# Moving the clearing of the count table between engines, and reordering layer-1 row stores, loads and block steps

A Trainium2 kernel in raw Bass, reviewed for correctness before it was run.

## The reference

~~~python
import numpy as np
import jax
import jax.numpy as jnp
def _softmax(x, axis=-1):
    return jax.nn.softmax(x, axis=axis)
def _gelu(x):
    return jax.nn.gelu(x, approximate=True)
def _silu(x):
    return jax.nn.silu(x)
def _sigmoid(x):
    return jax.nn.sigmoid(x)
def _layernorm(x, axis=-1, eps=1e-05):
    m = jnp.mean(x, axis=axis, keepdims=True)
    v = jnp.var(x, axis=axis, keepdims=True)
    return (x - m) / jnp.sqrt(v + eps)
def _scatter_add(tgt, idx, src, axis=0):
    return tgt.at[idx].add(src)
def _segment_sum(src, seg, n):
    return jax.ops.segment_sum(src, seg, n)
kernel_name = 'mk_gnn_preln_d1_gnn_r8_5a63aa'
def setup_inputs(seed: int=0):
    np.random.seed(seed)
    _w = jnp.asarray
    def _rec_inputs():
        import jax
        import jax.numpy as jnp
        _gk = jax.random.key(seed)
        x = -0.000202 + 1 * jax.random.normal(jax.random.fold_in(_gk, 1), (6250, 128), jnp.float32)
        src = jax.random.randint(jax.random.fold_in(_gk, 2), (100000,), 0, 6250, jnp.int32)
        dst = jax.random.randint(jax.random.fold_in(_gk, 3), (100000,), 0, 6250, jnp.int32)
        _o = jnp.argsort(dst, stable=True)
        src = src[_o]
        dst = dst[_o]
        edge_attr_128 = -8.16379e-05 + 0.999858 * jax.random.normal(jax.random.fold_in(_gk, 12), (100000, 128), jnp.float32)
        return (x, src, dst, edge_attr_128)
    x, src, dst, edge_attr_128 = _rec_inputs()
    def _L0_gnn_setup():
        import jax, jax.numpy as jnp
        import numpy as np
        N_NODES = 6250
        N_EDGES = 100000
        D = 128
        RRELU_SLOPE = (1.0 / 8.0 + 1.0 / 3.0) / 2.0
        def _layer(h, edge_feats, src, dst, deg, iso, Wn, Ws, Wi, num_nodes):
            msg = (h[src] + edge_feats) @ Wn.T
            agg = jax.ops.segment_sum(msg, dst, num_segments=num_nodes)
            agg = agg / jnp.maximum(deg, 1.0)[:, None]
            self_msg = jnp.where(iso[:, None], h @ Wi.T, h @ Ws.T)
            x = agg + self_msg
            return jnp.where(x >= 0, x, RRELU_SLOPE * x)
        key = jax.random.key(seed)
        ks = jax.random.split(key, 10)
        s = 1.0 / np.sqrt(D)
        return {'node_feats': jax.random.normal(ks[0], (N_NODES, D), dtype=jnp.float32), 'edge_feats': jax.random.normal(ks[1], (N_EDGES, D), dtype=jnp.float32), 'src': jax.random.randint(ks[2], (N_EDGES,), 0, N_NODES, dtype=jnp.int32), 'dst': jax.random.randint(ks[3], (N_EDGES,), 0, N_NODES, dtype=jnp.int32), 'Wn0': jax.random.uniform(ks[4], (D, D), jnp.float32, -s, s), 'Ws0': jax.random.uniform(ks[5], (D, D), jnp.float32, -s, s), 'Wi0': jax.random.uniform(ks[6], (D, D), jnp.float32, -s, s), 'Wn1': jax.random.uniform(ks[7], (D, D), jnp.float32, -s, s), 'Ws1': jax.random.uniform(ks[8], (D, D), jnp.float32, -s, s), 'Wi1': jax.random.uniform(ks[9], (D, D), jnp.float32, -s, s)}
    _L0_gnn_all = _L0_gnn_setup()
    _L0_gnn_in = {k: v for k, v in _L0_gnn_all.items() if k in ('Wn0', 'Ws0', 'Wi0', 'Wn1', 'Ws1', 'Wi1')}
    del _L0_gnn_all
    return {'x': x, 'src': src, 'dst': dst, 'edge_attr_128': edge_attr_128, 'L0_gnn_Wn0': _L0_gnn_in['Wn0'], 'L0_gnn_Ws0': _L0_gnn_in['Ws0'], 'L0_gnn_Wi0': _L0_gnn_in['Wi0'], 'L0_gnn_Wn1': _L0_gnn_in['Wn1'], 'L0_gnn_Ws1': _L0_gnn_in['Ws1'], 'L0_gnn_Wi1': _L0_gnn_in['Wi1']}
def reference(x, src, dst, edge_attr_128, L0_gnn_Wn0, L0_gnn_Ws0, L0_gnn_Wi0, L0_gnn_Wn1, L0_gnn_Ws1, L0_gnn_Wi1):
    import jax
    import jax.numpy as jnp
    def _L0_gnn_ref(node_feats, edge_feats, src, dst, Wn0, Ws0, Wi0, Wn1, Ws1, Wi1):
        import jax, jax.numpy as jnp
        import numpy as np
        N_NODES = 6250
        N_EDGES = 100000
        D = 128
        RRELU_SLOPE = (1.0 / 8.0 + 1.0 / 3.0) / 2.0
        def _layer(h, edge_feats, src, dst, deg, iso, Wn, Ws, Wi, num_nodes):
            msg = (h[src] + edge_feats) @ Wn.T
            agg = jax.ops.segment_sum(msg, dst, num_segments=num_nodes)
            agg = agg / jnp.maximum(deg, 1.0)[:, None]
            self_msg = jnp.where(iso[:, None], h @ Wi.T, h @ Ws.T)
            x = agg + self_msg
            return jnp.where(x >= 0, x, RRELU_SLOPE * x)
        num_nodes = node_feats.shape[0]
        deg = jax.ops.segment_sum(jnp.ones(src.shape[0], dtype=node_feats.dtype), dst, num_segments=num_nodes)
        iso = deg == 0
        h = _layer(node_feats, edge_feats, src, dst, deg, iso, Wn0, Ws0, Wi0, num_nodes)
        h = _layer(h, edge_feats, src, dst, deg, iso, Wn1, Ws1, Wi1, num_nodes)
        return h
    h = jnp.maximum(_layernorm(x, axis=-1), 0.0)
    x = x + _L0_gnn_ref(h, edge_attr_128, src, dst, L0_gnn_Wn0, L0_gnn_Ws0, L0_gnn_Wi0, L0_gnn_Wn1, L0_gnn_Ws1, L0_gnn_Wi1)
    return x
_drawn_inputs = setup_inputs
def setup_inputs(seed=0):
    import zlib
    import numpy as np
    out = dict(_drawn_inputs(seed))
    spreads = {}
    factors = {}
    for name, (base, spread) in spreads.items():
        noise = np.random.default_rng([zlib.crc32(name.encode()), seed]).standard_normal(out[name].shape)
        drawn = base * np.exp(spread * noise) if base else spread * noise
        out[name] = jnp.asarray(drawn.astype(out[name].dtype))
    for name, factor in factors.items():
        out[name] = (out[name] * factor).astype(out[name].dtype)
    return out
~~~

## The kernel before

This version passed the check below.

Parts that the change does not touch are left out, as marked.

~~~python
import concourse.bass as bass
from concourse import mybir
from contextlib import ExitStack
def gnn_program(nc, x, src, dst, edge_attr, Wn0, Ws0, Wi0, Wn1, Ws1, Wi1, out):
    fp32 = mybir.dt.float32
    bf16 = mybir.dt.bfloat16
    i32 = mybir.dt.int32
    i16 = mybir.dt.int16
    ALU = mybir.AluOpType
    ACT = mybir.ActivationFunctionType
    AX = mybir.AxisListType
    ds = bass.ds
    P = 128
    NODES, D = x.shape
    EDGES = src.shape[0]
    W = 144
    WU = 128
    BLOCK = 256
    BLOCKS = -(-NODES // BLOCK)
    COLS = BLOCKS * BLOCK
    WINDOWS = -(-COLS // W)
    TABLE = WINDOWS * W
    TAIL_N = NODES - (BLOCKS - 1) * BLOCK
    NB = 5
    STEPS = BLOCKS // NB
    TILES = 2 * BLOCKS
    UNITS = 16
    CHUNKS = 14
    UNIT = P * CHUNKS
    SPAN = 4
    ALL_CHUNKS = UNITS * CHUNKS
    HALF = ALL_CHUNKS // 2
    CW = 14
    CODES = TILES * CW
    COUNTED = UNITS * UNIT
    SLOTS = 16
    QUADS = 4
    QS = SLOTS // QUADS
    GROUP = P * SLOTS
    FULL = (EDGES - COUNTED) // GROUP
    GROUPS = FULL + 1
    TAIL_P = (EDGES - COUNTED - FULL * GROUP) // SLOTS
    ROUNDS = UNITS // 2
    GATHERED = (GROUPS, GROUPS - ROUNDS)
    POSITIONS = (0, 2, 3)
    BUILT0 = ALL_CHUNKS
    BUILT = ROUNDS * SLOTS
    assert BUILT == P
    SLOPE = (1.0 / 8.0 + 1.0 / 3.0) / 2.0
    EPS = 1e-5
    FIRST_B = 8
    LAG = 3
    AT_END = [BLOCKS - 2, BLOCKS - 1, ROUNDS - LAG, ROUNDS - LAG + 1, FIRST_B - 1]
    BATCHES = ((0, 2), (2, 5))
# ... lines 55 to 66 left out
    with ctx:
        def sb(name, shape, dt=fp32):
            return ctx.enter_context(nc.sbuf_tensor(name, shape, dt))
        def pb(name, shape):
            return ctx.enter_context(nc.psum_tensor(name, shape, fp32))
        def sem(name):
            return ctx.enter_context(nc.semaphore(name))
        h_dram = [nc.dram_tensor(f"h{layer}_rows", (COLS, D), fp32, kind="Internal").ap() for layer in range(2)]
        h_rows = [h.rearrange("(b p j) d -> p b (j d)", p=P, j=2) for h in h_dram]
        count_dram = nc.dram_tensor("count_units", (UNITS, P, TILES * WU), bf16, kind="Internal").ap()
# ... lines 77 to 117 left out
        in_u_edge = u_edge[:, 2:CHUNKS, :].rearrange("p k d -> p (k d)")
        def nth(buffer, i, count=1):
            return buffer[:, i * BLOCK:(i + count) * BLOCK]
        end_mean = [nth(in_hot, i) for i in range(5)]
# ... lines 122 to 124 left out
        with ExitStack() as setup:
            def setup_sb(name, shape, dt=fp32):
                return setup.enter_context(nc.sbuf_tensor(name, shape, dt))
# ... lines 128 to 177 left out
        s_idx_pad = sem("s_idx_pad")
        s_dst = sem("s_dst")
        s_src = sem("s_src")
        s_chk = sem("s_chk")
        s_w = sem("s_w")
        s_ident0 = sem("s_ident0")
        s_ident = sem("s_ident")
        s_iota = sem("s_iota")
        s_zeroed = sem("s_zeroed")
        s_eps = sem("s_eps")
        s_ends_part = sem("s_ends_part")
        s_ends_t = sem("s_ends_t")
        s_ends_out = sem("s_ends_out")
        s_ends = sem("s_ends")
        s_bases = sem("s_bases")
        s_bases_t = sem("s_bases_t")
        s_chk_b = sem("s_chk_b")
        s_chk_part = sem("s_chk_part")
        s_chk_t = sem("s_chk_t")
# ... lines 197 to 248 left out
        s_mark = sem("s_mark")
        def mark(engine):
            engine.sem_inc(s_mark, 1)
        def general(engine):
# ... lines 253 to 277 left out
        IN_ROUNDS = 2 * LAG - 1 + 3 * (ROUNDS - LAG)
        assert IN_ROUNDS + len(AT_END) == BLOCKS
        KINDS = ((GROUPS, SLOTS, 1), (UNITS, CHUNKS, 0))
        X_LAYER = GROUPS * (WINDOWS - 1) + UNITS * WINDOWS
        PRODUCTS = (UNITS, UNITS + 3 * ROUNDS)
# ... lines 283 to 286 left out
        def _(sp):
# ... lines 288 to 303 left out
            def as_rows(buffer):
                return buffer[:, :, :].rearrange("p j d -> p (j d)")
            def load_rows(layer, b, last=False):
                sp.dma_start(as_rows(row_in), h_rows[layer][:, ds(b, 1), :].rearrange("p b n -> p (b n)")
                             ).then_inc(n_row_in[layer], 16)
# ... lines 309 to 313 left out
            def load_edges(q, g, n):
                at = slice(q * QS * D, (q + 1) * QS * D)
                to = edge[:, q * QS:(q + 1) * QS, :].rearrange("p k d -> p (k d)")
                sp.wait_ge(s_used, QUADS * n + (q + 1))
# ... lines 318 to 321 left out
            def store_block(layer, b, i, last=False):
                m = i + layer * BLOCKS
                sp.wait_ge(n_rows, m + 1)
                if layer and last:
                    sp.dma_start(out_tail, y_rows[0:TAIL_N // 2, :, :].rearrange("p j d -> p (j d)")
                                 ).then_inc(n_store, 16)
                elif layer:
                    sp.dma_start(out_full[:, ds(b, 1), :].rearrange("p b n -> p (b n)"), as_rows(y_rows)
                                 ).then_inc(n_store, 16)
                else:
                    sp.dma_start(h_rows[1][:, ds(b, 1), :].rearrange("p b n -> p (b n)"),
                                 x_sb[:, ds(b, 1), :].rearrange("p b n -> p (b n)")).then_inc(n_store, 16)
                if layer:
                    sp.wait_ge(n_store, 16 * m + 16)
            def unit_rows(u):
                sp.wait_ge(u_win, u + 1)
                sp.dma_start(u_edge[:, :, :].rearrange("p k d -> p (k d)"),
                             edge_unit[:, ds(u, 1), :].rearrange("p u n -> p (u n)")).then_inc(u_rows, 16)
            def counts_of(half):
                return count[:, half, :, :].rearrange("p t w -> p (t w)")
            def store_counts(u, half):
                sp.wait_ge(u_cnt_added, CHUNKS * u + (CHUNKS + 1))
                sp.dma_start(count_units[:, ds(u, 1), :].rearrange("p u n -> p (u n)"), counts_of(half)
                             ).then_inc(u_stored, 16)
            def load_counts(u, half, used=None):
                if used is not None:
                    sp.wait_ge(u_prod, used)
                sp.dma_start(counts_of(half), count_units[:, ds(u, 1), :].rearrange("p u n -> p (u n)")
                             ).then_inc(u_count[half], 16)
            def end_loads(layer):
                sp.wait_ge(s_used, QUADS * (sum(GATHERED[:layer + 1]) + 1))
# ... lines 353 to 363 left out
            def end_stores(layer):
                for i, b in enumerate(AT_END):
                    sp.wait_ge(n_rows, layer * BLOCKS + IN_ROUNDS + i + 1)
                    rows_out = end_x[:, 2 * i:2 * i + 2, :].rearrange("p k d -> p (k d)") if layer else x_sb[:, b, :]
                    if layer and b == BLOCKS - 1:
                        sp.dma_start(out_tail, rows_out[0:TAIL_N // 2, :]).then_inc(n_store, 16)
                    else:
                        sp.dma_start((out_full if layer else h_rows[1])[:, b, :], rows_out).then_inc(n_store, 16)
                sp.wait_ge(n_store, 16 * BLOCKS * (layer + 1))
            def round_(layer, j, first=None, last=False):
                steps = {4 * 0 + g: (b, i) for b, i, g in blocks_of(j, first)}
                order = [b for b, _, _ in blocks_of(j, first)]
                order.append(None if last else FIRST_B + 2 * j + 1)
                done = 0
                for gi in range(4):
                    for q in range(QUADS):
# ... lines 380 to 382 left out
                        if q == 2 and gi - 1 in steps:
                            b, i = steps[gi - 1]
                            done += 1
                            if not layer and order[done] is not None:
                                sp.wait_ge(n_rows, i + 1)
                                mark(sp)
                                load_rows(layer, order[done])
                            store_block(layer, b, i)
                            if layer and order[done] is not None:
                                load_rows(layer, order[done])
                    if not layer and gi in (0, 2):
                        u = 2 * j + gi // 2
                        if gi or first != 0:
                            store_counts(u - 1, 1 - gi // 2)
                        unit_rows(u)
            def round_1(j, first=None, last=False):
                blocks = blocks_1(j, first)
                for pos in range(3):
                    if pos - 1 in blocks:
                        b, i = blocks[pos - 1]
                        store_block(1, b, i)
                        mark(sp)
                        if pos in blocks:
                            load_rows(1, blocks[pos][0])
                        elif not last:
                            load_rows(1, FIRST_B + 2 * j + 1)
                    if pos == 0 and first != 0:
                        load_counts(2 * j + 1, 1, used=3 * j + UNITS)
                    if pos == 2 and not last:
                        load_counts(2 * j + 2, 0, used=3 * j + (UNITS + 2))
            sp.wait_ge(s_used, QUADS)
            for q in range(QUADS):
                load_edges(q, 0, 0)
            mixed_sp = general(sp)
            with sp.If(mixed_sp == 0):
                for layer in range(2):
# ... lines 419 to 433 left out
                    if not layer:
                        store_counts(UNITS - 1, 1)
                        sp.wait_ge(u_stored, 16 * UNITS)
                        load_counts(0, 0)
                    end_stores(layer)
                    if not layer:
                        load_counts(1, 1, used=UNITS)
            with sp.If(mixed_sp != 0):
# ... lines 442 to 457 left out
                for layer in range(2):
# ... lines 459 to 464 left out
                    store_block(layer, BLOCKS - 1, BLOCKS - 1, last=True)
                    sp.wait_ge(n_store, 16 * BLOCKS * (layer + 1))
        @block.gpsimd
        def _(pool):
# ... lines 469 to 473 left out
            pool.iota(bound[:, 1:GROUPS].rearrange("o (i k) -> o i k", k=2),
                      pattern=[[BLOCK, (GROUPS - 1) // 2], [0, 2]], base=(FIRST_B - 1) * BLOCK,
                      channel_multiplier=0, allow_small_or_imprecise_dtypes=True)
            pool.iota(bound[:, GROUPS:GROUPS + UNITS], pattern=[[BLOCK // 2, UNITS]], base=-3 * BLOCK // 2,
                      channel_multiplier=0, allow_small_or_imprecise_dtypes=True)
            pool.iota(iota[:, :], pattern=[[1, W]], base=0, channel_multiplier=0,
                      allow_small_or_imprecise_dtypes=True)
            pool.iota(iota_lane[:, :], pattern=[[1, P]], base=0, channel_multiplier=0,
                      allow_small_or_imprecise_dtypes=True)
            pool.iota(iota_code[:, :], pattern=[[1, CODES]], base=0, channel_multiplier=0,
                      allow_small_or_imprecise_dtypes=True).then_inc(s_iota, 1)
            pool.wait_ge(s_ident0, 1)
            pool.affine_select(out=ident[:, :], in_=ident[:, :], compare_op=ALU.not_equal, fill=1.0,
                               base=0, pattern=[[-1, P]], channel_multiplier=1).then_inc(s_ident, 1)
            pool.memset(sums[:, 1:3, :], 0.0)
            pool.memset(sums[:, 0, COLS:TABLE], 0.0)
            pool.memset(lane[:, ALL_CHUNKS + BUILT:], 0.0)
            pool.memset(code[:, ALL_CHUNKS + BUILT:], 0.0)
            pool.memset(count[:, 0, :, :], 0.0).then_inc(s_zeroed, 1)
            top = pool.to_reg(COLS - 1)
            def gather(layer, k, s_done):
                pool.indirect_dma_start(
                    out=gath[:, k, :], out_offset=None, in_=h_dram[layer][:, :],
                    in_offset=bass.IndirectOffsetOnAxis(ap=idx[:, k:k + 1], axis=0),
                    bounds_check=top, oob_is_err=False).then_inc(s_done, 16)
            def gather_groups(layer, groups):
                with pool.Fori(0, groups) as g:
                    for q in range(QUADS):
                        pool.wait_ge(s_idx, QUADS * g + (QUADS * GROUPS * layer + q + 1))
                        mark(pool)
                        for k in range(q * QS, (q + 1) * QS):
                            gather(layer, k, s_gath[q])
            pool.wait_ge(s_h0, 16 * STEPS)
            mixed_pool = None
            for layer in range(2):
                if layer:
                    pool.wait_ge(n_store, 16 * BLOCKS)
                    with pool.If(mixed_pool == 0):
                        gather_groups(layer, GATHERED[1])
# ... lines 513 to 525 left out
        def _(act):
# ... lines 527 to 552 left out
            def indices(q, g, n):
                act.wait_ge(s_used, QUADS * n + (q + 1))
                act.activation(idx[:, q * QS:(q + 1) * QS],
                               src_sb[:, ds(g, 1), q * QS:(q + 1) * QS].rearrange("p g k -> p (g k)"),
                               ACT.Copy).then_inc(s_idx, 1)
            def product_out(m, node=p_node, to=made[:, :]):
                act.wait_ge(n_prod, m + 1)
                act.activation(to, node, ACT.Copy).then_inc(n_made, 1)
            def part_of_h(layer, part, c):
                if part:
                    act.wait_ge(s_rest[part - 1], layer * STEPS + c + 1)
                act.activation(h_parts[:, part, 2 * NB * c:2 * NB * (c + 1), :].rearrange("p t d -> p (t d)"),
                               x_sb[:, NB * c:NB * (c + 1), :].rearrange("p b n -> p (b n)"),
                               ACT.Copy).then_inc(s_part[part], 1)
            def code_hots(c, half):
                act.wait_ge(u_cnt, c + 1)
                act.activation(code_hot[:, half, :], iota_code[:, :], ACT.Abs, bias=code[:, ds(c, 1)]).then_inc(u_gap, 1)
                act.wait_ge(u_gap, c + 1)
                act.activation(code_hot[:, half, :], code_hot[:, half, :], ACT.Relu, bias=1.0, scale=-1.0).then_inc(u_code, 1)
            def unit_step(u, s):
                if s < 7:
                    for h in range(2):
                        code_hots(CHUNKS * u + (2 * s + h + 2), h)
            def round_(layer, j, first=None):
                n0, m0 = layer * GROUPS, layer * BLOCKS
                outs = {g + 1: i for _, i, g in blocks_of(j, first)}
                for gi in range(4):
                    n = 4 * j + (3 + gi)
                    for q in range(QUADS):
                        indices(q, n, n + n0)
                        if not layer and (gi or first != 0):
                            unit_step(2 * j + (gi - 1) // 2, (gi - 1) % 2 * 4 + q)
                        if q == 1 and gi in outs:
                            product_out(outs[gi] + m0)
            def round_1(j, first=None, last=False):
                blocks = blocks_1(j, first)
                for pos, gi in enumerate(POSITIONS):
                    for q in range(QUADS):
                        indices(q, 4 * j + (3 + gi), 3 * j + (GROUPS + 3 + pos))
                        for h in range(2):
                            if pos == 0:
                                code_hots(SLOTS * j + (BUILT0 + 10 + 2 * q + h), h)
                            if pos == 2 and not last:
                                code_hots(SLOTS * j + (BUILT0 + SLOTS + 2 + 2 * q + h), h)
                        if q == 1 and pos - 1 in blocks:
                            product_out(blocks[pos - 1][1] + BLOCKS)
            act.wait_ge(s_src, 48)
            mixed_act = None
            for layer in range(2):
                n0, m0 = layer * GROUPS, layer * BLOCKS
                for q in range(QUADS):
                    indices(q, 0, n0)
                if not layer:
                    mixed_act = general(act)
                with act.If(mixed_act == 0):
                    if layer:
                        act.wait_ge(n_rows, BLOCKS)
                    else:
                        act.wait_ge(s_h0, 16 * STEPS)
# ... lines 612 to 626 left out
                    if not layer:
                        act.wait_ge(s_chk_out, 1)
                        for h in range(2):
                            code_hots(h, h)
                        for j in range(LAG):
                            round_(0, j, first=j)
                        with act.Fori(LAG, ROUNDS) as j:
                            round_(0, j)
                        for s in range(4, 8):
                            unit_step(UNITS - 1, s)
                    else:
                        rounds_1(act, round_1)
                        product_out(IN_ROUNDS - 1 + BLOCKS)
                    for i in range(len(AT_END)):
                        product_out(IN_ROUNDS + i + m0, end_node[i], end_made[i])
                with act.If(mixed_act != 0):
                    with act.Fori(1, GROUPS) as g:
                        for q in range(QUADS):
                            indices(q, g, g + n0)
                    act.wait_ge(s_used, QUADS * (n0 + GROUPS + 1))
                    for kind, (items, slots, w0) in enumerate(KINDS):
                        table = (src_sb, u_src)[kind]
                        with act.Fori(0, items) as g:
                            act.wait_ge(x_win, g * (WINDOWS - w0) + (x_start(layer, kind) + 1))
                            act.activation(idx[:, 0:slots], table[:, ds(g, 1), :].rearrange("p g k -> p (g k)"),
                                           ACT.Copy).then_inc(x_idx, 1)
                    with act.Fori(0, BLOCKS) as b:
                        product_out(b + m0)
        @block.vector
        def _(dve):
# ... lines 657 to 759 left out
            link(dve.tensor_tensor(u_dst[:, :, :], u_dst[:, :, :],
                                   base_all[:, GROUPS:GROUPS + UNITS].unsqueeze(2).broadcast_to([P, UNITS, CHUNKS]),
                                   ALU.subtract))
            dve.wait_ge(s_zeroed, 1)
            def one_hots(to, table, k, g, s_ready):
                width = to.shape[2]
# ... lines 766 to 777 left out
            def add_group(layer, g, n):
                base = base_of(g)
                dve.wait_ge(s_used, QUADS * n + 2 * QUADS)
                add_window(layer, base, s_added)
            def group(layer, g, n, first=False, after=None, last_g=None, built_added=None):
                for q in range(QUADS):
                    if q == QUADS - 1 and not first:
# ... lines 785 to 789 left out
                    if after:
                        after(q)
            def lane_hots(c, half):
                dve.tensor_scalar(lane_hot[:, half, :], iota_lane[:, :], lane[:, ds(c, 1)], None,
                                  ALU.is_equal).then_inc(u_lane, 1)
# ... lines 795 to 801 left out
            def add_product(layer, item, v, width=WU):
                base = base_of(item)
                dve.wait_ge(u_prod, v + 1)
                into = sums[:, layer, ds(base, width)]
                dve.tensor_tensor(into, into, p_prod[:, 0:width], ALU.add).then_inc(u_prod_added, 1)
            def add_unit_windows(u):
                base = base_of(u + GROUPS)
                dve.wait_ge(u_win, u + 2)
                into = sums[:, 1:3, ds(base, WU)]
                dve.tensor_tensor(into, into, p_unit[:, 0:2 * WU].rearrange("p (i w) -> p i w", i=2),
                                  ALU.add).then_inc(u_win_added, 1)
            def unit_step(u, s, half, first=False, last=False):
                if s < 7:
                    if s == 0 and not first:
                        add_unit_windows(u - 1)
                    add_counts(CHUNKS * u + 2 * s, count[:, half, :, :], 0)
                    one_hots(u_hot, u_dst, slice(2 * s, 2 * s + 2), u, u_hots)
                    add_counts(CHUNKS * u + (2 * s + 1), count[:, half, :, :], 1)
                if s == 5 and not first:
                    add_product(0, u + (GROUPS - 1), u - 1)
                if s >= 5 and not last:
                    if s == 5 and not first:
                        dve.wait_ge(u_prod, u)
                        dve.wait_ge(u_stored, 16 * u)
                    third = slice((s - 5) * TILES // 3, (s - 4) * TILES // 3)
                    dve.memset(count[:, 1 - half, third, :], 0.0).then_inc(u_zero, 1)
            def own_parts(layer, b, own, lone, met):
                rdeg = sums[:, 2, ds(b * BLOCK, BLOCK)].rearrange("f (p j) -> f p j", j=2)
                for to, op in ((lone, ALU.is_gt), (met, ALU.is_lt)):
                    ins = dve.scalar_tensor_tensor(to.rearrange("f (p j) -> f p j", j=2), rdeg, 1.5,
                                                   own.rearrange("f j p -> f p j"), op, ALU.mult)
                ins.then_inc(n_parts, 1)
            def mean_of(to, cols, total):
                return dve.scalar_tensor_tensor(to, sums[:, 2, cols], 1.0, total, ALU.min, ALU.mult)
            def parts(layer, b, i):
                m = i + layer * BLOCKS
                cols = ds(b * BLOCK, BLOCK)
                if layer:
                    mean_of(mean[:, :], cols, sums[:, 1, cols])
                else:
                    at = 3 * m + chain[0]
                    dve.tensor_scalar(sums[:, 2, cols], sums[:, 2, cols], 0.5, None, ALU.max).then_inc(s_chain, 1)
                    dve.tensor_tensor(mean[:, :], sums[:, 0, cols], sums[:, 1, cols], ALU.add).then_inc(s_chain, 1)
                    dve.wait_ge(s_chain, at + 2)
                    mark(dve)
                    dve.reciprocal(sums[:, 2, cols], sums[:, 2, cols]).then_inc(s_chain, 1)
                    dve.wait_ge(s_chain, at + 3)
                    mean_of(mean[:, :], cols, mean[:, :])
                dve.wait_ge(n_in, m + 1)
                own_parts(layer, b, p_in, h_lone[:, :], h_met[:, :])
            def leaky(layer, i, buffer=made[:, :]):
                dve.wait_ge(n_made, i + (layer * BLOCKS + 1))
                dve.scalar_tensor_tensor(buffer, buffer, SLOPE, buffer,
                                         ALU.mult, ALU.max).then_inc(n_act, 1)
            def rows(layer, b, i):
                dve.wait_ge(n_out, i + (layer * BLOCKS + 1))
                if layer:
                    dve.tensor_tensor(y_rows[:, :, :], p_out, x_in[:, :, :], ALU.add).then_inc(n_rows, 1)
                else:
                    mark(dve)
                    dve.tensor_copy(x_sb[:, ds(b, 1), :].rearrange("p b (j d) -> p (b j) d", j=2), p_out
                                    ).then_inc(n_rows, 1)
            def end_cols(batch):
                i0, i1 = BATCHES[batch]
                return slice(AT_END[i0] * BLOCK, (AT_END[i0] + i1 - i0) * BLOCK)
            def end_rdegs():
                for batch in range(2):
                    cols = end_cols(batch)
                    dve.tensor_scalar(sums[:, 2, cols], sums[:, 2, cols], 0.5, None, ALU.max).then_inc(n_wide, 1)
                for batch in range(2):
                    cols = end_cols(batch)
                    dve.wait_ge(n_wide, batch + 1)
                    dve.reciprocal(sums[:, 2, cols], sums[:, 2, cols]).then_inc(n_wide, 1)
            def end_means(layer, batch):
                i0, i1 = BATCHES[batch]
# ... lines 877 to 880 left out
                else:
                    dve.tensor_tensor(means, sums[:, 0, cols], sums[:, 1, cols], ALU.add).then_inc(n_wide, 1)
                    dve.wait_ge(n_wide, 5 + batch)
                    mean_of(means, cols, means)
# ... lines 885 to 887 left out
            def end_rows_out(layer, i):
                dve.wait_ge(n_out, layer * BLOCKS + IN_ROUNDS + i + 1)
                if layer:
                    to = end_x[:, 2 * i:2 * i + 2, :]
                    dve.tensor_tensor(to, end_in[i], to, ALU.add).then_inc(n_rows, 1)
                else:
                    dve.tensor_copy(x_sb[:, AT_END[i], :].rearrange("p (j d) -> p j d", j=2), end_in[i]
                                    ).then_inc(n_rows, 1)
            def end_blocks(layer):
                def act_on(i):
# ... lines 898 to 931 left out
            def round_(layer, j, first=None):
# ... lines 933 to 935 left out
                for gi in range(4):
                    n = 4 * j + (3 + gi)
                    def after(q, gi=gi):
                        if not layer and (gi or first != 0):
                            u = 2 * j + (gi - 1) // 2
                            unit_step(u, (gi - 1) % 2 * 4 + q, (gi - 1) // 2 % 2, first=(first == 0 and gi in (1, 2)))
                        if gi - 1 in at_group and q == 1:
                            leaky(layer, at_group[gi - 1][1])
                        if gi - 1 in at_group and q == 2:
                            rows(layer, *at_group[gi - 1])
                    group(layer, n, n + n0, after=after)
                    if gi in at_group:
                        dve.wait_ge(s_added, n + (n0 + 1))
                        parts(layer, *at_group[gi])
            def add_built(c):
                for h in range(2):
                    add_counts(c + h, count_b, h)
            def round_1(j, first=None, last=False):
                blocks = blocks_1(j, first)
                for pos, gi in enumerate(POSITIONS):
                    g, n = 4 * j + (3 + gi), 3 * j + (GROUPS + 3 + pos)
                    def after(q, pos=pos, n=n):
                        if pos == 0:
                            add_built(SLOTS * j + (BUILT0 + 8 + 2 * q))
                        if pos == 2 and not last:
                            if q == 0:
                                dve.wait_ge(b_zero, j + 2)
                            add_built(SLOTS * j + (BUILT0 + SLOTS + 2 * q))
                        if pos - 1 in blocks and q == 1:
                            leaky(1, blocks[pos - 1][1])
                        if pos - 1 in blocks and q == 2:
                            rows(1, *blocks[pos - 1])
                        if q == 3:
                            if pos == 0 and first != 0:
                                add_product(1, 2 * j + (GROUPS - 1), 3 * j + (UNITS - 1))
                            if pos == 1:
                                dve.wait_ge(s_added, n + 1)
                                add_product(1, 4 * j + 4, 3 * j + UNITS, W)
                                if not last:
                                    dve.memset(count_b, 0.0).then_inc(b_zero, 1)
                            if pos == 2:
                                add_product(1, 2 * j + GROUPS, 3 * j + (UNITS + 1))
                    group(1, g, n, after=after, last_g=4 * j + 3 if pos == 1 else None,
                          built_added=3 * j + (UNITS + 2) if pos == 2 else None)
                    if pos in blocks:
                        dve.wait_ge(s_added, n + 1)
                        if pos == 1:
                            dve.wait_ge(u_prod_added, 3 * j + (UNITS + 2))
                        parts(1, *blocks[pos])
            mixed_dve = None
            for layer in range(2):
                n0 = layer * GROUPS
                if not layer:
                    codes_out()
                    weights_out()
                group(layer, 0, n0, first=True)
                if not layer:
                    mixed_dve = general(dve)
                chained = chain[0]
                with dve.If(mixed_dve == 0):
                    if not layer:
                        for part in range(2):
                            for c in range(STEPS):
                                rest_of_h(0, part, c)
                        dve.wait_ge(s_part[2], STEPS)
                        for h in range(2):
                            lane_hots(h, h)
                        dve.memset(sums[:, 0, 0:COLS], 0.0).then_inc(u_zero, 1)
                        dve.wait_ge(u_zero, 1)
                    else:
                        dve.wait_ge(n_store, 16 * BLOCKS)
                        dve.memset(count_b, 0.0).then_inc(b_zero, 1)
                    for g in range(1, 3):
                        def split(q, g=g):
                            for part in range(2):
                                c = QUADS * (g - 1) + q - part
                                if layer and 0 <= c < STEPS:
                                    rest_of_h(1, part, c)
# ... lines 1014 to 1018 left out
                    if layer:
                        rounds_1(dve, round_1)
                        leaky(1, IN_ROUNDS - 1)
                        rows(1, ROUNDS - 1 - LAG, IN_ROUNDS - 1)
                    else:
                        for j in range(LAG):
                            round_(0, j, first=j)
                        with dve.Fori(LAG, ROUNDS) as j:
                            round_(0, j)
                        for s in range(4, 8):
                            unit_step(UNITS - 1, s, 1, last=True)
                        add_unit_windows(UNITS - 1)
                    add_group(layer, GROUPS - 1, sum(GATHERED[:layer + 1]) - 1)
                    end_blocks(layer)
                with dve.If(mixed_dve != 0):
                    if not layer:
                        dve.wait_ge(s_h0, 16 * STEPS)
                        dve.memset(sums[:, 0, 0:COLS], 0.0).then_inc(u_zero, 1)
                        dve.wait_ge(u_zero, 1)
                    with dve.Fori(1, GROUPS) as g:
                        group(layer, g, g + n0)
                    add_group(layer, GROUPS - 1, n0 + GROUPS - 1)
                    dve.wait_ge(s_added, n0 + GROUPS + 1)
                    for kind, (items, slots, w0) in enumerate(KINDS):
                        table = (dst_sb, u_dst)[kind]
                        moves = x_start(layer, kind) + layer * (GROUPS + 2 * UNITS) + kind * GROUPS
                        per_item = WINDOWS - w0 + 1 + kind
                        with dve.Fori(0, items) as g:
                            here = table[:, ds(g, 1), :].rearrange("p g k -> p (g k)")
                            if kind:
                                dve.tensor_scalar(here, here, float(W), None, ALU.add).then_inc(x_moved, 1)
                                dve.wait_ge(x_moved, g * per_item + (moves + 1))
                                mark(dve)
                            with dve.Fori(0, WINDOWS - w0) as w:
                                m = g * (WINDOWS - w0) + w + x_start(layer, kind)
# ... lines 1054 to 1067 left out
        def _(pe):
# ... lines 1069 to 1095 left out
            nc.tensor.matmul(p_prod[:, 0:GROUPS + UNITS], ones[0:1, :], bases[:, :], start=True,
                             stop=True).then_inc(s_bases_t, 1)
            def turn_weights():
                pe.wait_ge(s_w, 16 * 6)
# ... lines 1100 to 1125 left out
            def product(v, counts, t0, t1, ready=None):
# ... lines 1127 to 1134 left out
                if t1 == TILES:
                    ins.then_inc(u_prod, 1)
            def unit_product(u, half, s):
                product(u, count[:, half, :, :], TILES * s // 5, TILES * (s + 1) // 5,
                        (u_cnt_added, CHUNKS * u + (CHUNKS + 1)))
# ... lines 1140 to 1148 left out
            UNIT_EDGES = {5: range(0, 7), 6: range(7, 12), 7: range(12, CHUNKS)}
            def unit_step(u, s, half, first=False):
                if s < 7:
                    chunk(CHUNKS * u + 2 * s, 0)
# ... lines 1153 to 1169 left out
            def turn_in(layer, i):
                loads = 16 * (layer + 1)
                pe.wait_ge(n_row_in[layer], loads * i + loads)
                turn(row_in, p_in)
            def turn(rows, to):
                for j in range(2):
                    ins = nc.tensor.transpose(to[:, j, :], rows[:, j, :], ident[:, :])
# ... lines 1177 to 1188 left out
            def end_blocks(layer):
# ... lines 1190 to 1195 left out
                pe.wait_ge(n_end_rows, (2 + 7 * layer) * 16)
                pe.wait_ge(n_rows, layer * BLOCKS + IN_ROUNDS)
                if not layer:
                    pe.wait_ge(u_win_added, UNITS + 1)
# ... lines 1200 to 1214 left out
            def round_(layer, j, first=None):
                n0 = layer * GROUPS
                at_group = {g: i for _, i, g in blocks_of(j, first)}
                for gi in range(4):
# ... lines 1219 to 1228 left out
                    group(layer, 4 * j + (n0 + 3 + gi), after=after)
            def round_1(j, first=None, last=False):
                blocks = blocks_1(j, first)
                for pos in range(3):
# ... lines 1233 to 1295 left out
_INS = ['x', 'src', 'dst', 'edge_attr_128', 'L0_gnn_Wn0', 'L0_gnn_Ws0', 'L0_gnn_Wi0',
        'L0_gnn_Wn1', 'L0_gnn_Ws1', 'L0_gnn_Wi1']
def kernel(**inputs):
# ... lines 1299 to 1304 left out
    for name in _INS:
        a = _np.ascontiguousarray(inputs[name])
        arrays[f"in_{name}"] = a
        args.append(nc.dram_tensor(f"in_{name}", a.shape, _mybir.dt.from_np(a.dtype), kind="ExternalInput").ap())
    args.append(nc.dram_tensor("out_0", inputs['x'].shape, _mybir.dt.float32, kind="ExternalOutput").ap())
# ... lines 1310 to 1313 left out
~~~

## The change

The change takes the clearing of the idle half of `count` off the Vector engine and gives it to the Scalar engine, as a Copy with scale 0.0, with `u_zero` handing the cleared half back. In layer 1 the Sync engine no longer stands still for each row store: it starts the next row load first, and the Vector engine waits on `n_store` only before it rewrites `y_rows`. Block products, `leaky` and `rows` move ahead of the count-building work at the same step, so the block chain finishes sooner. The clear of `sums` gets its own semaphore, `s_cleared`.

~~~diff
--- before.py
+++ after.py
@@ -183,8 +183,9 @@
         s_ident0 = sem("s_ident0")
         s_ident = sem("s_ident")
         s_iota = sem("s_iota")
         s_zeroed = sem("s_zeroed")
+        s_cleared = sem("s_cleared")
         s_eps = sem("s_eps")
         s_ends_part = sem("s_ends_part")
         s_ends_t = sem("s_ends_t")
         s_ends_out = sem("s_ends_out")
@@ -330,10 +331,8 @@
                                  ).then_inc(n_store, 16)
                 else:
                     sp.dma_start(h_rows[1][:, ds(b, 1), :].rearrange("p b n -> p (b n)"),
                                  x_sb[:, ds(b, 1), :].rearrange("p b n -> p (b n)")).then_inc(n_store, 16)
-                if layer:
-                    sp.wait_ge(n_store, 16 * m + 16)
             def unit_rows(u):
                 sp.wait_ge(u_win, u + 1)
                 sp.dma_start(u_edge[:, :, :].rearrange("p k d -> p (k d)"),
                              edge_unit[:, ds(u, 1), :].rearrange("p u n -> p (u n)")).then_inc(u_rows, 16)
@@ -399,14 +398,15 @@
                 blocks = blocks_1(j, first)
                 for pos in range(3):
                     if pos - 1 in blocks:
                         b, i = blocks[pos - 1]
-                        store_block(1, b, i)
+                        sp.wait_ge(n_rows, i + (BLOCKS + 1))
                         mark(sp)
                         if pos in blocks:
                             load_rows(1, blocks[pos][0])
                         elif not last:
                             load_rows(1, FIRST_B + 2 * j + 1)
+                        store_block(1, b, i)
                     if pos == 0 and first != 0:
                         load_counts(2 * j + 1, 1, used=3 * j + UNITS)
                     if pos == 2 and not last:
                         load_counts(2 * j + 2, 0, used=3 * j + (UNITS + 2))
@@ -488,9 +488,9 @@
             pool.memset(sums[:, 1:3, :], 0.0)
             pool.memset(sums[:, 0, COLS:TABLE], 0.0)
             pool.memset(lane[:, ALL_CHUNKS + BUILT:], 0.0)
             pool.memset(code[:, ALL_CHUNKS + BUILT:], 0.0)
-            pool.memset(count[:, 0, :, :], 0.0).then_inc(s_zeroed, 1)
+            pool.memset(count[:, :, :, :], 0.0).then_inc(s_zeroed, 1)
             top = pool.to_reg(COLS - 1)
             def gather(layer, k, s_done):
                 pool.indirect_dma_start(
                     out=gath[:, k, :], out_offset=None, in_=h_dram[layer][:, :],
@@ -568,35 +568,44 @@
                 act.wait_ge(u_cnt, c + 1)
                 act.activation(code_hot[:, half, :], iota_code[:, :], ACT.Abs, bias=code[:, ds(c, 1)]).then_inc(u_gap, 1)
                 act.wait_ge(u_gap, c + 1)
                 act.activation(code_hot[:, half, :], code_hot[:, half, :], ACT.Relu, bias=1.0, scale=-1.0).then_inc(u_code, 1)
-            def unit_step(u, s):
+            def unit_step(u, s, half, first=False, last=False):
                 if s < 7:
                     for h in range(2):
                         code_hots(CHUNKS * u + (2 * s + h + 2), h)
+                if s >= 5 and not last:
+                    if s == 5 and first:
+                        act.wait_ge(s_zeroed, 1)
+                    elif s == 5:
+                        act.wait_ge(u_prod, u)
+                        act.wait_ge(u_stored, 16 * u)
+                    third = count[:, 1 - half, (s - 5) * TILES // 3:(s - 4) * TILES // 3, :].rearrange("p t w -> p (t w)")
+                    act.activation(third, third, ACT.Copy, scale=0.0).then_inc(u_zero, 1)
             def round_(layer, j, first=None):
                 n0, m0 = layer * GROUPS, layer * BLOCKS
                 outs = {g + 1: i for _, i, g in blocks_of(j, first)}
                 for gi in range(4):
                     n = 4 * j + (3 + gi)
                     for q in range(QUADS):
                         indices(q, n, n + n0)
-                        if not layer and (gi or first != 0):
-                            unit_step(2 * j + (gi - 1) // 2, (gi - 1) % 2 * 4 + q)
                         if q == 1 and gi in outs:
                             product_out(outs[gi] + m0)
+                        if not layer and (gi or first != 0):
+                            unit_step(2 * j + (gi - 1) // 2, (gi - 1) % 2 * 4 + q, (gi - 1) // 2 % 2,
+                                      first=(first == 0 and gi in (1, 2)))
             def round_1(j, first=None, last=False):
                 blocks = blocks_1(j, first)
                 for pos, gi in enumerate(POSITIONS):
                     for q in range(QUADS):
                         indices(q, 4 * j + (3 + gi), 3 * j + (GROUPS + 3 + pos))
+                        if q == 1 and pos - 1 in blocks:
+                            product_out(blocks[pos - 1][1] + BLOCKS)
                         for h in range(2):
                             if pos == 0:
                                 code_hots(SLOTS * j + (BUILT0 + 10 + 2 * q + h), h)
                             if pos == 2 and not last:
                                 code_hots(SLOTS * j + (BUILT0 + SLOTS + 2 + 2 * q + h), h)
-                        if q == 1 and pos - 1 in blocks:
-                            product_out(blocks[pos - 1][1] + BLOCKS)
             act.wait_ge(s_src, 48)
             mixed_act = None
             for layer in range(2):
                 n0, m0 = layer * GROUPS, layer * BLOCKS
@@ -632,9 +641,9 @@
                             round_(0, j, first=j)
                         with act.Fori(LAG, ROUNDS) as j:
                             round_(0, j)
                         for s in range(4, 8):
-                            unit_step(UNITS - 1, s)
+                            unit_step(UNITS - 1, s, 1, last=True)
                     else:
                         rounds_1(act, round_1)
                         product_out(IN_ROUNDS - 1 + BLOCKS)
                     for i in range(len(AT_END)):
@@ -809,23 +818,19 @@
                 dve.wait_ge(u_win, u + 2)
                 into = sums[:, 1:3, ds(base, WU)]
                 dve.tensor_tensor(into, into, p_unit[:, 0:2 * WU].rearrange("p (i w) -> p i w", i=2),
                                   ALU.add).then_inc(u_win_added, 1)
-            def unit_step(u, s, half, first=False, last=False):
+            def unit_step(u, s, half, first=False):
                 if s < 7:
                     if s == 0 and not first:
                         add_unit_windows(u - 1)
+                        dve.wait_ge(u_zero, 3 * u)
+                        mark(dve)
                     add_counts(CHUNKS * u + 2 * s, count[:, half, :, :], 0)
                     one_hots(u_hot, u_dst, slice(2 * s, 2 * s + 2), u, u_hots)
                     add_counts(CHUNKS * u + (2 * s + 1), count[:, half, :, :], 1)
                 if s == 5 and not first:
                     add_product(0, u + (GROUPS - 1), u - 1)
-                if s >= 5 and not last:
-                    if s == 5 and not first:
-                        dve.wait_ge(u_prod, u)
-                        dve.wait_ge(u_stored, 16 * u)
-                    third = slice((s - 5) * TILES // 3, (s - 4) * TILES // 3)
-                    dve.memset(count[:, 1 - half, third, :], 0.0).then_inc(u_zero, 1)
             def own_parts(layer, b, own, lone, met):
                 rdeg = sums[:, 2, ds(b * BLOCK, BLOCK)].rearrange("f (p j) -> f p j", j=2)
                 for to, op in ((lone, ALU.is_gt), (met, ALU.is_lt)):
                     ins = dve.scalar_tensor_tensor(to.rearrange("f (p j) -> f p j", j=2), rdeg, 1.5,
@@ -855,8 +860,9 @@
                                          ALU.mult, ALU.max).then_inc(n_act, 1)
             def rows(layer, b, i):
                 dve.wait_ge(n_out, i + (layer * BLOCKS + 1))
                 if layer:
+                    dve.wait_ge(n_store, 16 * i + 16 * BLOCKS)
                     dve.tensor_tensor(y_rows[:, :, :], p_out, x_in[:, :, :], ALU.add).then_inc(n_rows, 1)
                 else:
                     mark(dve)
                     dve.tensor_copy(x_sb[:, ds(b, 1), :].rearrange("p b (j d) -> p (b j) d", j=2), p_out
@@ -954,18 +960,18 @@
                 blocks = blocks_1(j, first)
                 for pos, gi in enumerate(POSITIONS):
                     g, n = 4 * j + (3 + gi), 3 * j + (GROUPS + 3 + pos)
                     def after(q, pos=pos, n=n):
+                        if pos - 1 in blocks and q == 1:
+                            leaky(1, blocks[pos - 1][1])
+                        if pos - 1 in blocks and q == 2:
+                            rows(1, *blocks[pos - 1])
                         if pos == 0:
                             add_built(SLOTS * j + (BUILT0 + 8 + 2 * q))
                         if pos == 2 and not last:
                             if q == 0:
                                 dve.wait_ge(b_zero, j + 2)
                             add_built(SLOTS * j + (BUILT0 + SLOTS + 2 * q))
-                        if pos - 1 in blocks and q == 1:
-                            leaky(1, blocks[pos - 1][1])
-                        if pos - 1 in blocks and q == 2:
-                            rows(1, *blocks[pos - 1])
                         if q == 3:
                             if pos == 0 and first != 0:
                                 add_product(1, 2 * j + (GROUPS - 1), 3 * j + (UNITS - 1))
                             if pos == 1:
@@ -999,10 +1005,10 @@
                                 rest_of_h(0, part, c)
                         dve.wait_ge(s_part[2], STEPS)
                         for h in range(2):
                             lane_hots(h, h)
-                        dve.memset(sums[:, 0, 0:COLS], 0.0).then_inc(u_zero, 1)
-                        dve.wait_ge(u_zero, 1)
+                        dve.memset(sums[:, 0, 0:COLS], 0.0).then_inc(s_cleared, 1)
+                        dve.wait_ge(s_cleared, 1)
                     else:
                         dve.wait_ge(n_store, 16 * BLOCKS)
                         dve.memset(count_b, 0.0).then_inc(b_zero, 1)
                     for g in range(1, 3):
@@ -1025,17 +1031,17 @@
                             round_(0, j, first=j)
                         with dve.Fori(LAG, ROUNDS) as j:
                             round_(0, j)
                         for s in range(4, 8):
-                            unit_step(UNITS - 1, s, 1, last=True)
+                            unit_step(UNITS - 1, s, 1)
                         add_unit_windows(UNITS - 1)
                     add_group(layer, GROUPS - 1, sum(GATHERED[:layer + 1]) - 1)
                     end_blocks(layer)
                 with dve.If(mixed_dve != 0):
                     if not layer:
                         dve.wait_ge(s_h0, 16 * STEPS)
-                        dve.memset(sums[:, 0, 0:COLS], 0.0).then_inc(u_zero, 1)
-                        dve.wait_ge(u_zero, 1)
+                        dve.memset(sums[:, 0, 0:COLS], 0.0).then_inc(s_cleared, 1)
+                        dve.wait_ge(s_cleared, 1)
                     with dve.Fori(1, GROUPS) as g:
                         group(layer, g, g + n0)
                     add_group(layer, GROUPS - 1, n0 + GROUPS - 1)
                     dve.wait_ge(s_added, n0 + GROUPS + 1)
~~~

## The check

The check is the build for the chip, then a run in the instruction-level simulator with its race detector on. The run must end, and the outputs must be finite and agree with the reference within bounds. The ways it can end:

A. it passes
B. a data race: two accesses to the same memory (SBUF, PSUM or DRAM) that nothing orders, a PSUM bank conflict among them
C. a semaphore race: a wait that different increments can meet, or an increment or clear that is not ordered with a wait and can change what the wait sees
D. deadlock or hang: instructions wait on each other for ever, whether the build finds the cycle, the simulator stops, or the run times out
E. NaN or inf turns up in an output or on the way
F. wrong values: finite, but they differ from the reference by more than the check allows
G. a read of memory that was never written or still holds another tile's data, or an access out of bounds
H. the build refuses the kernel: no space, an operand or instruction that the hardware rules do not allow, or a check of the builder such as low-precision accumulation
I. the chip stops the program with an error

## The review, before the run

Constants used: BLOCKS=25, UNITS=16, CHUNKS=14, ROUNDS=8, LAG=3, IN_ROUNDS=20, TILES=50.

**`u_zero` counts.** Only ACT increments it now, three times for each of units 0 to 14. Unit 15 runs with `last=True`. DVE waits `u_zero >= 3*u` at s=0 of unit u≥1, which is exactly the thirds that ACT cleared during unit u-1. The old increment from the `sums` clear went to `s_cleared` in both branches, so no offset of one remains in the code shown. The thirds are tiles 0:16, 16:33 and 33:50, which cover all 50. ACT's half, `(gi - 1) // 2 % 2`, gives 1,0,0,1 for gi=0..3, the same as DVE's.

**Who still uses the half being cleared.** At unit u, ACT clears the half of unit u-1. It waits `u_prod >= u`, so PE has read it, and `u_stored >= 16*u`, so the DMA has read it. PE and SP had themselves waited for `u_cnt_added`, so DVE's adds are ordered too. Unit 0 takes the `s_zeroed` arm.

**Uninitialised read.** The Copy reads what it clears. Pool now clears `count[:, :, :, :]`, so the first read of half 1 finds zeros. Later reads find finite counts, and 0.0 times those is 0. Setup scratch laid over half 1 could race with the wider memset. Half 0 was already cleared there without trouble, and no such view is shown.

**`u_stored` as a semaphore.** This place deserves the least trust. ACT's wait for 16*u must not be met by increments of store u. ACT issues `code_hots` for chunks 12 and 13 before that wait, so they do not order it. The order has to come another way. ACT's `indices` for q=2 follow the wait, and the q=2 gathers need them; that gives the order only if PE reaches chunk s=6 after those gathers. Then come DVE's add, `u_cnt_added`, and SP's store u. Whether it does lies in PE's code, which is not shown.

**Deadlock, layer 0.** ACT's wait at gi=2, q=1 needs store 2j-1, which SP issues at the end of gi=0. Its wait at gi=0 of the next round needs store 2j, from the end of gi=2. DVE's wait at gi=1, q=0 needs ACT's gi=0, q=3, which asks nothing of DVE's gi=1. All of these point backwards.

**Moved `product_out`, `leaky` and `rows`.** ACT and DVE prepare chunks two ahead, so PE's chunks at step q use code and lane hots from step q-1. Waiting for `n_prod` or `n_out` before the hots of step q are made closes no cycle, provided PE's node product comes before its q=1 chunks and the work that raises `n_out` before its q=2 chunks. The old `leaky` also stood at q=1.

**`y_rows` and `n_store`.** `rows(1, i)` waits `16*i + 400`, which means all 25 layer-0 stores and i layer-1 stores. Store i is issued only after `rows(1, i)`, so at most one round store is in flight at any such wait, and partial DMA counts cannot mix. No wait on `n_store` stands between store 19 and the five end stores. The only remaining wait is for the total, 800, which every increment must reach.

**`row_in`, `x_in`, `p_in`.** `load_rows` still follows `sp.wait_ge(n_rows, i + (BLOCKS + 1))`, so `rows` has finished with `x_in` and `p_out`. PE waits for 32 per block on `n_row_in[1]`, so DVE sees `x_in` landed through `n_out`. A residual doubt is an end buffer that shares bytes with `y_rows`, since store 19 is no longer waited for by itself. Nothing shown suggests one.

**Layer 1 reuse of `count`.** The last ACT clear is in unit 14, on half 1. Unit 15's adds, store and product follow it before `load_counts(1, 1, used=UNITS)`.

**Numerics and build.** Row and count values are unchanged, the clear is exact, one semaphore is added, and the access patterns are contiguous.

Chances: A 0.75, B 0.07, C 0.06, D 0.05, E 0.01, F 0.03, G 0.01, H 0.02, I 0.00.

Forecast: A.

## The result

The version passed the check.

## An earlier try

An earlier version of this change read memory that it had not written, or went out of bounds:

~~~text
RuntimeError: Attempt to read data for sbuf tensor count (id: 21) accessed memory that's uninitialized
~~~

From that version to this one:

~~~diff
--- before.py
+++ after.py
@@ -178,18 +178,19 @@
         s_idx_pad = sem("s_idx_pad")
         s_dst = sem("s_dst")
         s_src = sem("s_src")
         s_chk = sem("s_chk")
         s_w = sem("s_w")
         s_ident0 = sem("s_ident0")
         s_ident = sem("s_ident")
         s_iota = sem("s_iota")
         s_zeroed = sem("s_zeroed")
+        s_cleared = sem("s_cleared")
         s_eps = sem("s_eps")
         s_ends_part = sem("s_ends_part")
         s_ends_t = sem("s_ends_t")
         s_ends_out = sem("s_ends_out")
         s_ends = sem("s_ends")
         s_bases = sem("s_bases")
         s_bases_t = sem("s_bases_t")
         s_chk_b = sem("s_chk_b")
         s_chk_part = sem("s_chk_part")
@@ -482,19 +483,19 @@
             pool.iota(iota_code[:, :], pattern=[[1, CODES]], base=0, channel_multiplier=0,
                       allow_small_or_imprecise_dtypes=True).then_inc(s_iota, 1)
             pool.wait_ge(s_ident0, 1)
             pool.affine_select(out=ident[:, :], in_=ident[:, :], compare_op=ALU.not_equal, fill=1.0,
                                base=0, pattern=[[-1, P]], channel_multiplier=1).then_inc(s_ident, 1)
             pool.memset(sums[:, 1:3, :], 0.0)
             pool.memset(sums[:, 0, COLS:TABLE], 0.0)
             pool.memset(lane[:, ALL_CHUNKS + BUILT:], 0.0)
             pool.memset(code[:, ALL_CHUNKS + BUILT:], 0.0)
-            pool.memset(count[:, 0, :, :], 0.0).then_inc(s_zeroed, 1)
+            pool.memset(count[:, :, :, :], 0.0).then_inc(s_zeroed, 1)
             top = pool.to_reg(COLS - 1)
             def gather(layer, k, s_done):
                 pool.indirect_dma_start(
                     out=gath[:, k, :], out_offset=None, in_=h_dram[layer][:, :],
                     in_offset=bass.IndirectOffsetOnAxis(ap=idx[:, k:k + 1], axis=0),
                     bounds_check=top, oob_is_err=False).then_inc(s_done, 16)
             def gather_groups(layer, groups):
                 with pool.Fori(0, groups) as g:
                     for q in range(QUADS):
@@ -567,19 +568,21 @@
                 act.wait_ge(u_cnt, c + 1)
                 act.activation(code_hot[:, half, :], iota_code[:, :], ACT.Abs, bias=code[:, ds(c, 1)]).then_inc(u_gap, 1)
                 act.wait_ge(u_gap, c + 1)
                 act.activation(code_hot[:, half, :], code_hot[:, half, :], ACT.Relu, bias=1.0, scale=-1.0).then_inc(u_code, 1)
             def unit_step(u, s, half, first=False, last=False):
                 if s < 7:
                     for h in range(2):
                         code_hots(CHUNKS * u + (2 * s + h + 2), h)
                 if s >= 5 and not last:
-                    if s == 5 and not first:
+                    if s == 5 and first:
+                        act.wait_ge(s_zeroed, 1)
+                    elif s == 5:
                         act.wait_ge(u_prod, u)
                         act.wait_ge(u_stored, 16 * u)
                     third = count[:, 1 - half, (s - 5) * TILES // 3:(s - 4) * TILES // 3, :].rearrange("p t w -> p (t w)")
                     act.activation(third, third, ACT.Copy, scale=0.0).then_inc(u_zero, 1)
             def round_(layer, j, first=None):
                 n0, m0 = layer * GROUPS, layer * BLOCKS
                 outs = {g + 1: i for _, i, g in blocks_of(j, first)}
                 for gi in range(4):
                     n = 4 * j + (3 + gi)
@@ -997,20 +1000,20 @@
                 chained = chain[0]
                 with dve.If(mixed_dve == 0):
                     if not layer:
                         for part in range(2):
                             for c in range(STEPS):
                                 rest_of_h(0, part, c)
                         dve.wait_ge(s_part[2], STEPS)
                         for h in range(2):
                             lane_hots(h, h)
-                        dve.memset(sums[:, 0, 0:COLS], 0.0).then_inc(u_zero, 1)
-                        dve.wait_ge(u_zero, 1)
+                        dve.memset(sums[:, 0, 0:COLS], 0.0).then_inc(s_cleared, 1)
+                        dve.wait_ge(s_cleared, 1)
                     else:
                         dve.wait_ge(n_store, 16 * BLOCKS)
                         dve.memset(count_b, 0.0).then_inc(b_zero, 1)
                     for g in range(1, 3):
                         def split(q, g=g):
                             for part in range(2):
                                 c = QUADS * (g - 1) + q - part
                                 if layer and 0 <= c < STEPS:
                                     rest_of_h(1, part, c)
@@ -1030,20 +1033,20 @@
                             round_(0, j)
                         for s in range(4, 8):
                             unit_step(UNITS - 1, s, 1)
                         add_unit_windows(UNITS - 1)
                     add_group(layer, GROUPS - 1, sum(GATHERED[:layer + 1]) - 1)
                     end_blocks(layer)
                 with dve.If(mixed_dve != 0):
                     if not layer:
                         dve.wait_ge(s_h0, 16 * STEPS)
-                        dve.memset(sums[:, 0, 0:COLS], 0.0).then_inc(u_zero, 1)
-                        dve.wait_ge(u_zero, 1)
+                        dve.memset(sums[:, 0, 0:COLS], 0.0).then_inc(s_cleared, 1)
+                        dve.wait_ge(s_cleared, 1)
                     with dve.Fori(1, GROUPS) as g:
                         group(layer, g, g + n0)
                     add_group(layer, GROUPS - 1, n0 + GROUPS - 1)
                     dve.wait_ge(s_added, n0 + GROUPS + 1)
                     for kind, (items, slots, w0) in enumerate(KINDS):
                         table = (dst_sb, u_dst)[kind]
                         moves = x_start(layer, kind) + layer * (GROUPS + 2 * UNITS) + kind * GROUPS
                         per_item = WINDOWS - w0 + 1 + kind
                         with dve.Fori(0, items) as g:
~~~

## Why

The riskiest place is the clear that now reads what it clears. `act.activation(third, third, ACT.Copy, scale=0.0)` takes `count[:, 1 - half, ...]` as its input, where the old `dve.memset` took none. The first clear comes in unit 0, where `half` is 0, so it reads half 1.

The earlier try decides this point. There Pool ran `pool.memset(count[:, 0, :, :], 0.0)`, and the run stopped with a read of tensor `count` that "accessed memory that's uninitialized". This version clears `count[:, :, :, :]`, and ACT takes `act.wait_ge(s_zeroed, 1)` before that first read. From then on the Copy reads finite counts, and 0.0 times a finite count is 0.

The second place is the count on `u_zero`. ACT adds 3 in each of units 0 to 14, which makes 45. DVE waits `dve.wait_ge(u_zero, 3 * u)` at s=0, at most 3·15 = 45. The slices 0:16, 16:33 and 33:50 cover all 50 tiles.

In the earlier try the clear of `sums` also incremented `u_zero`, while this wait was the same. With one extra increment, the wait for 3u is met when one third of unit u-1 is still uncleared. By itself that wait would then not keep DVE from adding into tiles 33:50 before the Copy wiped them. `s_cleared` removes the extra increment. That try stopped on the uninitialised read, so what the offset would have done was not run.

The third place is reuse of the half. Before the first third of each unit from 1 on, ACT waits `u_prod >= u` and `u_stored >= 16 * u`, so both the product and the store of unit u-1 have finished reading. For the wait on `u_stored` to be sound, the increments of store u must not arrive in time to help meet it.

Store u waits for `u_cnt_added` to reach `CHUNKS * u + (CHUNKS + 1)`. DVE adds chunks 12 and 13 at s=6, in the q=2 step. ACT issues `indices` for q=2 after its wait at q=1. Those `indices` fill quad q=2 of the group after the one in which PE runs its s=6 chunks, so they do not close the order. PE's lines there are left out, but the race detector raised nothing.

The fourth place is `y_rows`. SP no longer waits for each layer-1 round store. Instead `rows` waits `dve.wait_ge(n_store, 16 * i + 16 * BLOCKS)`. That is the 25 layer-0 stores and i layer-1 stores. Store i waits for `n_rows`, which `rows(1, i)` raises only after its own wait, so later stores cannot supply the count. For i=19 the number is 704, and the end stores wait for `n_rows` of at least 46, which comes after that step. Writing 16 less would have let DVE overwrite `y_rows` while store i-1 was reading it.

The fifth place is the early `load_rows`. It follows `sp.wait_ge(n_rows, i + (BLOCKS + 1))`, the same value that `store_block` waits for. `rows` has therefore finished with `x_in`, and the store reads only `y_rows`. Loading before that wait would have raced with `rows`, if the second load of a layer-1 block, in lines left out, fills `x_in`.

The moved `product_out`, `leaky` and `rows` closed no cycle, since the run ended.

The evidence leaves several things open. No run isolates `s_cleared`, the `s_zeroed` wait on ACT or the `n_store` wait. No message names the side of the `mixed_*` branches that the run took. The earlier try's stop on `count` points to the `== 0` side, where the Copy stands, so the other side's use of the new waits may be untested. Any gain in time is also not shown.

## On a chip

The pass does not show that a ScalarE Copy with scale 0.0 writes exact zeros on silicon, and no chip run is shown. The Trainium skill's page "ScalarE activation tables: per-element evaluation and per-set limits" gives an fp32 multiply-add first and a per-function special result for ±0, so zero is expected for finite counts, though the page does not list Copy's own value. The same page gives NaN its own special result, so unwritten bytes that read as NaN need not come out as zero, and the widened memset matters on a chip as well.

## The review in hindsight

The forecast was right. The deciding step was "The Copy reads what it clears. Pool now clears `count[:, :, :, :]`, so the first read of half 1 finds zeros." That is the fault on which the earlier try stopped, and the review closed it with the right line. The count of 3u against ACT's clears, with "no offset of one remains", also covered a second weakness of that try.

The place it trusted least, `u_stored`, was worked out through the q=2 `indices` and marked as resting on PE code left out. The run reported no race there, but those `indices` are not what orders store u.

One step was weaker than it reads: "Half 0 was already cleared there without trouble" says nothing about the bytes of half 1. The run answers that.

## What to carry to other kernels

When a memset is replaced by a multiply by zero on a float view, as with this Copy on bf16 `count`, the clear becomes a read: find the first write of every byte it touches, order that write before the first trip, and check that every value it later reads is finite. When a semaphore's increments move to another engine, list every remaining increment of it, one-time setup clears among them, and compare the sum with each wait. When a completion wait moves from the issuer of a DMA to the engine that rewrites the buffer, check that no later transfer on that semaphore can be issued before the wait is met, unless its issuer knows by then that the counted ones are complete.
